# A change to a kernel

A Trainium2 kernel in Tile. Each change is traced through the code before it is run; then its result is given, and at the end why.

## The inputs

From the reference program:

~~~python
kernel_name = 'mk_conv_preact_d2_conv_nchw512_3b9ad1'
~~~

The reference program's inputs, by name, type and shape:

~~~text
x: float32 [8, 512, 48, 48]
L0_conv_Wq: float32 [512, 512]
L0_conv_bq: float32 [512]
L0_conv_Wkv: float32 [1024, 512]
L0_conv_bkv: float32 [1024]
L1_conv_in_proj_w: float32 [4, 512, 128]
L1_conv_conv_w: float32 [4, 256, 4]
L1_conv_conv_b: float32 [4, 256]
L1_conv_x_proj_w: float32 [4, 40, 256]
L1_conv_dt_proj_w: float32 [4, 256, 8]
L1_conv_dt_proj_b: float32 [4, 256]
L1_conv_A_log: float32 [4, 256, 16]
L1_conv_D: float32 [4, 256]
L1_conv_out_proj_w: float32 [4, 128, 256]
~~~

## The kernel

This version passes the check below. Parts that the changes do not touch are left out, as marked.

~~~python
from contextlib import ExitStack
import numpy as np
import concourse.bass as bass
import concourse.tile as tile
from concourse import mybir
from concourse._compat import with_exitstack
F32 = mybir.dt.float32
AF = mybir.ActivationFunctionType
ALU = mybir.AluOpType
AX = mybir.AxisListType
PSUM = bass.MemoryType.PSUM
DRAM = bass.MemoryType.DRAM
P = 128
T = 128
LC = 384
NG = 2
SLOTS = 8
TAIL = 128
BANKS = 6
DEPTH = 3
LEAD = 11
ALONE = 4
BEFORE, PERIOD, DENSE, FIRST = 62, 16, 11, -110
C_ID, C_MASK, C_GRP, C_ALL, C_TRI, C_SEL, C_END = 0, 128, 256, 384, 512, 640, 642
def constants():
    c = np.zeros((P, C_END), np.float32)
    p = np.arange(P)
    c[:, C_ID : C_ID + P] = p[:, None] == p[None, :]
    c[:, C_MASK : C_MASK + P] = p[:, None] <= p[None, :]
    c[:, C_GRP : C_GRP + P] = np.where(p[:, None] // 16 == p[None, :] // 16, 1.0 / 16.0, 0.0)
    same = p[:, None] % 64 == p[None, :] % 64
    c[:, C_ALL : C_ALL + P] = same
    c[:, C_TRI : C_TRI + P] = same & (p[:, None] // 64 <= p[None, :] // 64)
    for e in range(2):
        c[e * 64 : e * 64 + 64, C_SEL + e] = 1.0
    return c
@with_exitstack
def attention_then_mamba_kernel(
# ... lines 39 to 54 left out
):
    nc = tc.nc
    B, _, L = x.shape
    NS = 16
    NC = L // LC
    assert L % LC == 0 and LC % T == 0
    cpool = ctx.enter_context(tc.tile_pool(name="consts", bufs=1))
    wpool = ctx.enter_context(tc.tile_pool(name="weights", bufs=1))
    apool = ctx.enter_context(tc.tile_pool(name="attention", bufs=1))
    mpool = ctx.enter_context(tc.tile_pool(name="mamba", bufs=2))
    small = ctx.enter_context(tc.tile_pool(name="small", bufs=2))
    dpool = ctx.enter_context(tc.tile_pool(name="scratch", bufs=4, space=DRAM))
    ps1 = ctx.enter_context(tc.tile_pool(name="ps1", bufs=1, space=PSUM))
    psx = ctx.enter_context(tc.tile_pool(name="psx", bufs=1, space=PSUM))
    psy = ctx.enter_context(tc.tile_pool(name="psy", bufs=1, space=PSUM))
    cst = cpool.tile([P, C_END], F32, name="cst")
# ... lines 71 to 75 left out
    k_tri = cst[:, C_TRI : C_TRI + P]
    hsel = cst[:, C_SEL : C_SEL + 2]
    pair_sum = k_all[:, 0:64]
    wq_sb = cpool.tile([P, 4, 1536], F32, name="wq_sb")
    bqkv_sb = cpool.tile([P, 12], F32, name="bqkv_sb")
    nc.sync.dma_start(out=bqkv_sb, in_=bqkv)
    def load_projections(o):
        src = wqkv.rearrange("(t p) c -> p t c", p=P)
        for j in range(3):
            cols = slice(j * 512 + o * P, j * 512 + (o + 1) * P)
            nc.sync.dma_start(out=wq_sb[:, :, cols], in_=src[:, :, cols])
    power = cpool.tile([P, 4], F32, name="power")
    nc.gpsimd.memset(power, -0.5)
    dbcs = [cpool.tile([64, LC], F32, name=f"dbc_{i}") for i in range(2)]
    for t in dbcs:
        nc.gpsimd.memset(t[32:64, :], 1.0)
    drs = [cpool.tile([P, 2, 1 + LC], F32, name=f"dr_{i}") for i in range(2)]
    for t in drs:
        nc.gpsimd.memset(t[:, :, 0:1], 0.0)
    spare = [ps1.tile([P, 512], F32, name=f"bank{i}") for i in range(BANKS)]
    class Banks:
        def __init__(self):
            self.held = []
        def __call__(self):
            self.held.append(spare.pop(0))
            return self.held[-1]
        def free(self, n=1):
            for _ in range(n):
                spare.append(self.held.pop(0))
    stores, half_no = [], [0]
    def save(out, in_):
        stores.append((half_no[0], out, in_))
    def flush(every=True):
        while stores and (every or stores[0][0] <= half_no[0] - 2):
            _, o, i = stores.pop(0)
            nc.sync.dma_start(out=o, in_=i)
    def group_norm(stats, n, name, bufs):
        bank = Banks()
        yield "1", 1
        mv = small.tile([P, n, 2], F32, tag=f"mv{n}", name=f"mv_{name}", bufs=1)
        for ct in range(n):
            nc.vector.bn_aggr(mv[:, ct, :], stats[:, ct].rearrange("p c s -> p (c s)"))
        mean_ps = bank()
        nc.tensor.matmul(mean_ps[:, 0:n], grp, mv[:, :, 0], start=True, stop=True)
        yield "1", 0
        gm = small.tile([P, 3, n], F32, tag=f"gm{n}", name=f"gm_{name}", bufs=1)
        nc.vector.tensor_copy(gm[:, 0, :], mean_ps[:, 0:n])
        bank.free()
        nc.vector.tensor_sub(gm[:, 1, :], mv[:, :, 0], gm[:, 0, :])
        nc.vector.tensor_mul(gm[:, 2, :], gm[:, 1, :], gm[:, 1, :])
        nc.vector.tensor_add(gm[:, 2, :], gm[:, 2, :], mv[:, :, 1])
        yield "0", 1
        var_ps = bank()
        nc.tensor.matmul(var_ps[:, 0:n], grp, gm[:, 2, :], start=True, stop=True)
        yield "1", 0
        nc.vector.tensor_scalar_add(gm[:, 2, :], var_ps[:, 0:n], 1e-5)
        bank.free()
        norm = small.tile([P, 3, n], F32, tag=f"norm{n}", name=f"norm_{name}", bufs=bufs)
        nc.gpsimd.tensor_tensor(norm[:, 0, :], gm[:, 2, :], power[:, 0:n], ALU.pow)
# ... lines 135 to 140 left out
        )
        return norm
    norms, xns, x1s, done, ksums = {}, {}, {}, {}, {}
    def statistics(b):
        xv = x[b].rearrange("(t p) l -> p t l", p=P)
        stats = small.tile([P, 4, NC, 6], F32, tag="stats_a", name=f"stats_a{b}", bufs=1)
        if b == 0:
            xs = []
            def load(c):
                t = mpool.tile([P, 4, 1 + LC], F32, tag="u", name=f"xs_{c}", bufs=5)[:, :, 0:LC]
                nc.sync.dma_start(out=t, in_=xv[:, :, c * LC : (c + 1) * LC])
                xs.append(t)
# ... lines 153 to 174 left out
    def piece(b, i):
        ct, c = i // NC, i % NC
        xs = apool.tile([P, LC], F32, tag="xs", name=f"xs_{b}_{i}", bufs=2)
        nc.sync.dma_start(out=xs, in_=x[b][ct * P : (ct + 1) * P, c * LC : (c + 1) * LC])
        return xs
    fetched = {}
    def fetch(m):
        if m == len(parts):
            return
        b, o, c = parts[m]
        if (o, c) == (0, 0):
            xns[b] = dpool.tile([512, L], F32, tag="xn", name=f"xn_{b}", bufs=B)
            x1s[b] = dpool.tile([512, L], F32, tag="x1", name=f"x1_{b}", bufs=B)
        xn = apool.tile([P, 4, LC], F32, tag="xn", name=f"xn_{b}_{o}_{c}", bufs=2)
        src = (x[b] if o == 0 else xns[b]).rearrange("(t p) l -> p t l", p=P)
        nc.sync.dma_start(out=xn, in_=src[:, :, c * LC : (c + 1) * LC])
        fetched[m] = xn
    read, passes = [0], {}
    def chunk(m):
        b, o, c = parts[m]
        n = f"{b}_{o}_{c}"
        bank = Banks()
        NT = LC // T
        cols, tile_rows = slice(c * LC, (c + 1) * LC), slice(o * P, (o + 1) * P)
        subs = [slice(i * T, (i + 1) * T) for i in range(NT)]
        heads_of = [slice(par * 64, par * 64 + 64) for par in range(2)]
        def at(j, gap=1):
            return times[m] + j, gap
        def new(tag, bufs=1, shape=(P, LC)):
            return apool.tile(list(shape), F32, tag=tag, name=f"{tag}_{n}", bufs=bufs)
        def project(j):
            ps = bank()[:, 0:LC]
            for kt in range(4):
                nc.tensor.matmul(
                    ps,
                    wq_sb[:, kt, j * 512 + o * P : j * 512 + (o + 1) * P],
                    xn[:, kt, :],
                    start=(kt == 0),
                    stop=(kt == 3),
                )
            return ps, bqkv_sb[:, j * 4 + o : j * 4 + o + 1]
        def feature(ps, bias):
            ex = new("ex", 2)
            nc.scalar.activation(ex, ps, AF.Exp, bias=bias)
            nc.scalar.activation(ps, ps, AF.Relu, bias=bias)
            return ex
        if o == 0:
            yield at(-4), 0
            while b not in norms or m not in fetched:
                yield "1w", 0
            xn, norm = fetched.pop(m), norms[b]
            for ct in range(4):
                if ct:
# ... lines 228 to 231 left out
                    norm[:, 0, ct : ct + 1],
                    norm[:, 1, ct : ct + 1],
                    ALU.mult,
                    ALU.add,
                )
            save(xns[b].rearrange("(t p) l -> p t l", p=P)[:, :, cols], xn)
        yield at(0), 1
        if o:
            xn = fetched.pop(m)
        if c == 0:
            passes[b, o] = (
                small.tile([P, 4, 64], F32, tag="S", name=f"S_{b}_{o}", bufs=2),
                small.tile([P, 1, NC, 6], F32, tag="stats_m", name=f"stats_m{b}_{o}", bufs=2),
                None
                if o == 3
                else dpool.tile([64, L], F32, tag="ksum", name=f"ksum_{b}_{o}", bufs=3 * B),
# ... lines 248 to 250 left out
        if o:
            before = new("before")
            for h in heads_of:
                nc.sync.dma_start(out=before[h], in_=passes[b, o - 1][2][:, cols])
        qp, qb = project(0)
        yield at(1), 0
        ex = feature(qp, qb)
        yield at(2), 0
        q = new("q", 2)
        nc.vector.scalar_tensor_tensor(q, ex, 1.0, qp, ALU.min, ALU.add)
        bank.free()
        yield at(2, 0), 1
        kp, kb = project(1)
        yield at(3), 0
        ex = feature(kp, kb)
        yield at(4), 0
        k = new("k", 2)
        nc.vector.scalar_tensor_tensor(k, ex, 1.0, kp, ALU.min, ALU.add)
        bank.free()
        yield at(4, 0), 1
        vp, vb = project(2)
        yield at(6), 0
        vT = new("vT")
        nc.scalar.activation(vT, vp, AF.Identity, bias=vb)
        bank.free()
        yield at(7), 1
        kc = bank()[:, 0:LC]
        nc.tensor.matmul(kc, k_tri, k, start=True, stop=(o == 0))
        if o:
            nc.tensor.matmul(kc, ident, before, start=False, stop=True)
        yield at(8), 0
        if ksum is not None:
            kept = new("kept")
            nc.scalar.copy(kept[64:128], kc[64:128])
            save(ksum[:, cols], kept[64:128])
        yield at(9), 0
        pr = new("pr")
        nc.vector.tensor_mul(pr, q, kc)
        bank.free()
        yield at(9, 0), 2
        turned = []
        for src in (k, vT):
            ps = bank()[:, 0:LC].rearrange("p (i t) -> p i t", i=NT)
            for i in range(NT):
                nc.tensor.transpose(ps[:, i, :], src[:, subs[i]], ident)
            turned.append(ps)
        yield at(10), 0
        kl, v = new("kl", 1, (P, NT, P)), new("v", 1, (P, NT, P))
        nc.scalar.copy(kl, turned[0])
        nc.scalar.copy(v, turned[1])
        bank.free(2)
        yield at(11), 1
        more = NT if c + 1 < NC else NT - 1
        ds = bank()[:, 0 : NT * 64].rearrange("p (i d) -> p i d", i=NT)
        for i in range(more):
            for h in heads_of:
                nc.tensor.matmul(ds[h, i, :], kl[:, i, h], v[:, i, h], start=True, stop=True)
        yield at(12), 0
        while read[0] < m:
            yield "1w", 0
        place = range(NT + 1) if c % 2 == 0 else range(NT, -1, -1)
        for i in range(more):
            if c == 0 and i == 0:
                nc.vector.tensor_copy(S[:, place[1], :], ds[:, 0, :])
            else:
                nc.vector.tensor_add(S[:, place[i + 1], :], S[:, place[i], :], ds[:, i, :])
        bank.free()
        yield at(12, 0), 1
        den = bank()[:, 0 : 2 * NT]
        for i in range(NT):
            nc.tensor.matmul(den[:, 2 * i : 2 * i + 2], pr[:, subs[i]], hsel, start=True, stop=True)
        yield at(13), 0
        rd = small.tile([P, 2 * NT], F32, tag="rd", name=f"rd_{n}", bufs=1)
        nc.vector.tensor_scalar_add(rd, den, 1e-10)
        bank.free()
        nc.vector.reciprocal(rd, rd)
        yield at(14), 0
        rdb = new("rdb", 1, (P, 2 * NT, 64))
        nc.scalar.copy(rdb, rd.unsqueeze(2).to_broadcast([P, 2 * NT, 64]))
        yield at(15), 1
        rb = bank()[:, 0:LC].rearrange("p (i t) -> p i t", i=NT)
        for i in range(NT):
            nc.tensor.transpose(
                rb[:, i, :], rdb[:, 2 * i : 2 * i + 2, :].rearrange("p e d -> p (e d)"), ident
            )
        yield at(17), 0
        nc.vector.tensor_mul(q, q, rb.rearrange("p i t -> p (i t)"))
        bank.free()
        xr = new("xr")
        nc.sync.dma_start(out=xr, in_=x[b][tile_rows, cols])
        yield at(18), 2
        scs = [bank()[:, 0:LC].rearrange("p (i t) -> p i t", i=NT) for h in heads_of]
        for i in range(NT):
            for h, sc in zip(heads_of, scs):
                nc.tensor.matmul(sc[:, i, :], k[h, subs[i]], q[h, subs[i]], start=True, stop=True)
        yield at(20), 0
        sms = []
        for par, sc in enumerate(scs):
            sm = new(f"sm{par}", 1, (P, NT, T))
            nc.vector.tensor_mul(sm, sc, mask.unsqueeze(1).to_broadcast([P, NT, T]))
            sms.append(sm)
        bank.free(2)
        yield at(21), 1
        ops = bank()[:, 0:LC]
        for i in range(NT):
            old = c > 0 or i > 0
            for h, sm in zip(heads_of, sms):
                if old:
                    nc.tensor.matmul(
                        ops[h, subs[i]], S[h, place[i], :], q[h, subs[i]], start=True, stop=False
                    )
            for h, sm in zip(heads_of, sms):
                nc.tensor.matmul(ops[h, subs[i]], v[:, i, h], sm[:, i, :], start=not old, stop=True)
        read[0] = m + 1
        yield at(23), 0
        nc.vector.tensor_add(xr, xr, ops)
        bank.free()
        nc.vector.bn_stats(stats[:, 0, c, :], xr)
        save(x1s[b][tile_rows, cols], xr)
        if c + 1 == NC:
            norm = yield from group_norm(stats, 1, f"m{b}_{o}", 8)
            flush()
            done[b, o] = norm
    class Stream:
        def __init__(self, z, samples):
            self.z, self.samples = z, samples
            self.xi = cpool.tile([P, 3 + L], F32, name=f"xi_{z}")
            nc.gpsimd.memset(self.xi[:, 0:3], 0.0)
            self.b = None
            self.block = -1
            self.ready = 0
        def weights(self):
            n, z, s = self.n, self.z, self.s
            wi = wpool.tile([P, 512], F32, tag=f"wi{z}", name=f"wi_{n}")
            nc.sync.dma_start(out=wi, in_=win[s])
            wk = wpool.tile([P, 4, 256], F32, tag=f"wk{z}", name=f"wk_{n}")
            nc.sync.dma_start(
                out=wk.rearrange("p k d -> p (k d)"), in_=wconv[s].to_broadcast([P, 1024])
            )
            wo = wpool.tile([P, 2, P], F32, tag=f"wo{z}", name=f"wo_{n}")
            nc.sync.dma_start(out=wo, in_=wout[s])
            wx = wpool.tile([P, 2, 40], F32, tag=f"wx{z}", name=f"wx_{n}")
            nc.sync.dma_start(out=wx, in_=wxp[s])
            wd = wpool.tile([64, 256], F32, tag=f"wd{z}", name=f"wd_{n}")
            nc.sync.dma_start(out=wd[32:40, :], in_=wdt[s])
            nc.sync.dma_start(out=wd[40:41, :], in_=bdt[s])
            pv = wpool.tile([P, 4], F32, tag=f"pv{z}", name=f"pv_{n}")
            nc.sync.dma_start(out=pv[:, 0:2], in_=bconv[s])
            nc.sync.dma_start(out=pv[:, 2:4], in_=dskip[s])
            av = wpool.tile([P, 4, NS // 2], F32, tag=f"av{z}", name=f"av_{n}")
            nc.sync.dma_start(out=av, in_=alog[s])
            self.w = wi, wk, wo, wx, wd, pv, av
        def scale_weights(self):
            wi, wk, wo, wx, wd, pv, av = self.w
            yield "2", 0
            nc.scalar.activation(av, av, AF.Exp)
            for k in range(4):
                yield "1", 0
                nc.gpsimd.tensor_tensor(wk[:, k, :], wk[:, k, :], wi[:, 0:256], ALU.mult)
            nc.gpsimd.tensor_scalar_mul(av, av, -1.0)
            self.scaled = True
        def move_on(self):
# ... lines 413 to 421 left out
            self.state = small.tile(
                [P, 2, NS // 2, 2], F32, tag=f"state{self.z}", name=f"state_{self.n}", bufs=1
            )
            self.fsum = small.tile([P, NC], F32, tag=f"fsum{self.z}", name=f"fsum_{self.n}", bufs=1)
            self.fm = dpool.tile([P, L], F32, tag="fm", name=f"fm_{self.n}")
# ... lines 427 to 429 left out
        def pass_on(self):
            xi = self.xi
            old = None
            if self.b is not None:
                old = self.b, self.s, self.n, self.fm
                wt = small.tile([P, 4], F32, tag="wt", name=f"wt_{self.n}")
# ... lines 436 to 452 left out
            if not last:
                if self.fresh:
                    self.sums = norm[:, 2, :]
                else:
                    sums = small.tile([P, 2], F32, tag="sums", name=f"sums_{self.n}", bufs=3)
# ... lines 458 to 464 left out
            def loads(c):
                fu = xb = xa = None
                cols = slice(c * LC, (c + 1) * LC)
                if not last:
                    xb = mpool.tile([P, LC], F32, tag="xb", name=f"xb_{self.n}_{c}")
                    nc.sync.dma_start(out=xb, in_=x1s[self.b][s * P : (s + 1) * P, cols])
                if old is not None:
                    fu = mpool.tile([P, LC], F32, tag="fu", name=f"fu_{old[2]}_{c}")
                    nc.sync.dma_start(out=fu, in_=old[3][:, cols])
                    xa = mpool.tile([P, LC], F32, tag="xo", name=f"xo_{old[2]}_{c}")
                    nc.sync.dma_start(out=xa, in_=x1s[old[0]][old[1] * P : (old[1] + 1) * P, cols])
                return fu, xb, xa
            now = loads(0)
            for c in range(NC):
# ... lines 479 to 490 left out
                if old is not None:
                    yield "1", 0
                    if c + 1 < NC:
                        now = loads(c + 1)
                    nc.gpsimd.tensor_tensor(fu, fu, xi[:, icols], ALU.add)
                    yield "1", 0
                    if not last and self.fresh:
                        nc.scalar.activation(xi[:, icols], xb, AF.Identity, **normed)
                    elif not last:
                        nc.gpsimd.tensor_tensor(xi[:, icols], xb, fu, ALU.add)
                    self.ready = c + 1
                    yield "1", 0
                    nc.gpsimd.tensor_tensor(xa, xa, fu, ALU.add)
                    save(out[old[0], old[1] * P : (old[1] + 1) * P, cols], xa)
                else:
                    yield "1", 0
                    if c + 1 < NC:
                        now = loads(c + 1)
                self.ready = c + 1
    class Job:
        def __init__(self, stream, index, start):
            self.stream, self.block, self.c, self.start = stream, index // NC, index % NC, start
            self.B, self.C, self.dr, self.dxr = {}, {}, {}, {}
        def prepare(self):
            st, c = self.stream, self.c
            n = self.n = f"{st.n}_{c}"
            self.w = wi, wk, wo, wx, wd, pv, av = st.w
            self.state, self.fsum, self.fm = st.state, st.fsum, st.fm
            xi, c0 = st.xi, c * LC
            bank = Banks()
            def conv(h):
                xc = bank()[:, 0:LC]
                for k in range(4):
                    nc.tensor.matmul(
                        xc,
                        wk[:, k, h * P : (h + 1) * P],
                        xi[:, c0 + k : c0 + k + LC],
                        start=(k == 0),
                        stop=(k == 3),
                    )
                return xc
            def gate(h):
                zp = bank()[:, 0:LC]
                nc.tensor.matmul(
                    zp,
                    wi[:, 256 + h * P : 256 + (h + 1) * P],
                    xi[:, c0 + 3 : c0 + 3 + LC],
                    start=True,
                    stop=True,
                )
                return zp
            while converting or not st.scaled:
                yield "1w", 0
            converting.append(n)
            yield "1", 1
            xc0 = conv(0)
            yield "2", 2
            xc1 = conv(1)
            zp0 = gate(0)
            yield "1", 0
            xs = self.xs = mpool.tile([P, 2, LC], F32, tag="xs", name=f"xs_{n}")
            sz = self.sz = [
                mpool.tile([P, LC], F32, tag="sz", name=f"sz_{n}_{h}", bufs=5) for h in range(2)
            ]
            ahead(DEPTH + 2)
            nc.scalar.activation(xs[:, 0, :], xc0, AF.Silu, bias=pv[:, 0:1])
            bank.free()
            zp1 = gate(1)
            nc.scalar.activation(xs[:, 1, :], xc1, AF.Silu, bias=pv[:, 1:2])
            nc.scalar.activation(sz[0], zp0, AF.Silu)
            nc.scalar.activation(sz[1], zp1, AF.Silu)
            converting.clear()
            bank.free(3)
            yield "1", 1
            dps = bank()
            for h in range(2):
                nc.tensor.matmul(
                    dps[0:40, 0:LC], wx[:, h, :], xs[:, h, :], start=(h == 0), stop=(h == 1)
                )
            dbc = dbcs[self.start // SLOTS % 2]
            yield "1", 0
            nc.scalar.copy(dbc[0:40, :], dps[0:40, 0:LC])
            bank.free()
            scr = dpool.tile([2 * NS, LC], F32, tag="scr", name=f"scr_{n}")
            save(scr, dbc[0 : 2 * NS, :])
            yield "1", 2
            vps = []
            for h in range(2):
                vp = bank()[:, 0:LC]
                nc.tensor.matmul(
                    vp, wd[32:41, h * P : (h + 1) * P], dbc[32:41, :], start=True, stop=True
                )
                vps.append(vp)
            while spreading:
                yield "1w", 0
            spreading.append(n)
            yield "1", 0
            delta = mpool.tile([P, 2, LC], F32, tag="delta", name=f"delta_{n}", bufs=1)
            ahead(DEPTH + 2)
            for h in range(2):
                nc.scalar.activation(delta[:, h, :], vps[h], AF.Softplus)
            bank.free(2)
            yield "2", 0
            def spread(what):
                s = dpool.tile([256, LC], F32, tag="dscr", name=f"{what}_{n}", bufs=6)
                nc.sync.dma_start(out=s.rearrange("(h p) l -> p h l", h=2), in_=delta)
                return s.rearrange("(h g d) l -> h d g l", h=2, g=2)
            dsrc = spread("dscr")
            src = scr.rearrange("(q i m f) l -> q m i (f l)", q=4, m=2, i=2)
            def pairs(t, rows):
                for i in range(2):
                    nc.sync.dma_start(out=t[i * 64 : i * 64 + 64], in_=rows)
            def steps(h):
                self.dr[h] = drs[h]
                pairs(self.dr[h][:, :, 1 : 1 + LC], dsrc[h])
            def scaled(h):
                self.dxr[h] = mpool.tile([P, 2, LC], F32, tag="dxr", name=f"dxr_{n}_{h}")
                pairs(self.dxr[h], xsrc[h])
            def rows(m, q):
                t = mpool.tile([P, NG, LC], F32, tag="BC"[m], name=f"{'BC'[m]}_{n}_{q}", bufs=4)
                for i in range(2):
                    nc.sync.dma_start(
                        out=t[i * 64 : i * 64 + 64].rearrange("p j l -> p (j l)"),
                        in_=src[q, m, i].partition_broadcast(64),
                    )
                (self.B, self.C)[m][q] = t
            for h in range(2):
                yield "1", 0
                nc.gpsimd.tensor_tensor(delta[:, h, :], delta[:, h, :], xs[:, h, :], ALU.mult)
            first = 2 * self.start
            yield "2", 0
            xsrc = spread("xscr")
            spreading.clear()
            yield first - 7, 0
            flush()
            steps(0)
            rows(0, 0)
# ... lines 628 to 630 left out
            rows(0, 1)
            self.prepared = True
            yield first - 3, 0
            rows(0, 2)
# ... lines 635 to 642 left out
            yield first + 2, 0
            rows(1, 2)
            yield first + 3, 0
            steps(1)
            yield first + 4, 0
            rows(1, 3)
        prepared = closed = False
        def inputs(self, h):
            self.dxp = psx.tile([P, 2, LC - TAIL], F32, tag="dxp", name=f"dxp_{self.n}_{h}")
            nc.scalar.copy(self.dxp, self.dxr[h][:, :, 0 : LC - TAIL])
        def skip(self, h):
            self.yp = yp
            nc.scalar.activation(
                yp[:, 0:LC], self.xs[:, h, :], AF.Copy, scale=self.w[5][:, 2 + h : 3 + h]
            )
        def last_product(self, s):
            shape, cols = [P, NG, 2, TAIL], slice(LC - TAIL, LC)
            u = mpool.tile([P, NG, 2, 1 + LC], F32, tag="u", name=f"u_{self.n}_{s}", bufs=5)
            if self.c:
                h, q = s // 4, s % 4 * NG
                nc.scalar.copy(u[:, :, :, 0], self.state[:, h, q : q + NG, :])
            nc.gpsimd.tensor_tensor(
                u[:, :, :, 1 + LC - TAIL :],
                self.B[s % 4][:, :, cols].unsqueeze(2).to_broadcast(shape),
                self.dxr[s // 4][:, :, cols].unsqueeze(1).to_broadcast(shape),
                ALU.mult,
            )
            return u
        def product(self, s, u):
            shape, cols = [P, NG, 2, LC - TAIL], slice(0, LC - TAIL)
            nc.vector.tensor_mul(
                u[:, :, :, 1 : 1 + LC - TAIL],
                self.B[s % 4][:, :, cols].unsqueeze(2).to_broadcast(shape),
                self.dxp.unsqueeze(1).to_broadcast(shape),
            )
        def decay(self, s, i):
            h, q, j, g = s // 4, s % 4 * NG, i // 2, i % 2
            dA = spare.pop(0)
            cols = slice(0 if self.c else 1, 1 + LC)
            nc.scalar.activation(
                dA[:, cols],
                self.dr[h][:, g, cols],
                AF.Exp,
                scale=self.w[6][:, 2 * h + g, q + j : q + j + 1],
            )
            return dA
        def scan(self, s, i, u, dA):
            j, g = i // 2, i % 2
            cols = slice(0 if self.c else 1, 1 + LC)
            nc.vector.tensor_tensor_scan(
                u[:, j, g, cols],
                dA[:, cols],
                u[:, j, g, cols],
                0.0,
                ALU.mult,
                ALU.add,
            )
            spare.append(dA)
        def weigh(self, s, u):
            h, q = s // 4, s % 4 * NG
            if self.c + 1 < NC:
                nc.gpsimd.tensor_copy(self.state[:, h, q : q + NG, :], u[:, :, :, LC])
            h = u[:, :, :, 1:]
            nc.gpsimd.tensor_tensor(
                h, h, self.C[s % 4].unsqueeze(2).to_broadcast([P, NG, 2, LC]), ALU.mult
            )
        def gather(self, s, u):
            for j in range(NG):
                for g in range(2):
                    nc.tensor.matmul(
                        self.yp[g * 64 : g * 64 + 64, 0:LC],
                        pair_sum,
                        u[:, j, g, 1:],
                        start=False,
                        stop=(s % 4 == 3 and j == NG - 1),
                        skip_group_check=True,
                    )
        def gated(self, h):
            if h == 0:
                self.yz = mpool.tile([P, 2, LC], F32, tag="yz", name=f"yz_{self.n}", bufs=1)
            nc.vector.tensor_mul(self.yz[:, h, :], self.yp[:, 0:LC], self.sz[h])
        def project(self):
            self.bank = Banks()
            self.xm = self.bank()
            for h in range(2):
                nc.tensor.matmul(
                    self.xm[:, 0:LC],
                    self.w[2][:, h, :],
                    self.yz[:, h, :],
                    start=(h == 0),
                    stop=(h == 1),
                )
        def maximum(self):
            c = self.c
            fg = mpool.tile([P, LC], F32, tag="fg", name=f"fg_{self.n}", bufs=1)
            nc.vector.scalar_tensor_tensor(
                fg,
                self.xm[:, 0:LC],
                1.0,
                self.stream.xi[:, 3 + c * LC : 3 + (c + 1) * LC],
                ALU.mult,
                ALU.max,
                accum_out=self.fsum[:, c : c + 1],
            )
            self.bank.free()
            save(self.fm[:, c * LC : (c + 1) * LC], fg)
    yp = psy.tile([P, 512], F32, name="yp")
    nc.tensor.matmul(yp[:, 0:LC], ident, cst[:, 0:LC], start=True, stop=True)
    streams = [Stream(z, list(range(z, B, 2))) for z in range(2)]
    turns = [1, 0, 1, 0, 1, 1, 0, 1, 0, 1, 0, 0]
    total = 4 * NC * (B // 2)
    jobs, count = [], [0, 0]
    while min(count) < total:
        z = 0 if len(jobs) < ALONE else turns[(len(jobs) - ALONE) % len(turns)]
        if count[z] == total:
            z = 1 - z
        jobs.append(Job(streams[z], count[z], len(jobs) * SLOTS))
        count[z] += 1
    slots = SLOTS * len(jobs)
    class Task:
        def __init__(self, gen, start=0, before=None):
            self.gen, self.stages, self.last, self.start = gen, 0, half_no[0], start
            self.before = before
            self.need = next(gen, None)
        def step(self):
            self.stages += 1
            self.last = half_no[0]
            self.need = next(self.gen, None)
        def fits(self):
            before = self.before
            if before is not None and before.need is not None and before.stages < self.stages + 6:
                return False
            return self.need[1] <= len(spare)
        def due(self):
            when = self.need[0]
            if isinstance(when, tuple):
                return half_no[0] >= when[0] and half_no[0] - self.last >= when[1]
            if isinstance(when, int):
                return half_no[0] >= when
            return half_no[0] - self.last >= int(when[0])
        def finish(self):
            while self.need is not None:
                self.step()
    converting, spreading = [], []
    tasks, heads = [], []
    def first_scan(b, o):
        own = [j.start for j in jobs if j.stream is streams[b % 2]]
        return own[(b // 2 * 4 + o) * NC]
    parts, times = [], []
    for b, o in sorted(((b, o) for b in range(B) for o in range(4)), key=lambda t: first_scan(*t)):
        for c in range(NC):
            when = 2 * first_scan(b, o) - BEFORE - (NC - 1 - c) * PERIOD
            times.append(max(when, times[-1] + DENSE) if times else FIRST)
            parts.append((b, o, c))
    def finale(job):
        yield "0", 1
        job.project()
        yield "1", 0
        job.maximum()
        if job.c == NC - 1:
            yield from job.stream.pass_on()
    begun, put, counted = 0, 0, list(range(1, B))
    def begin(latest):
        nonlocal begun, put
        while counted and times[parts.index((counted[0], 0, 0))] - 64 <= half_no[0]:
            tasks.append(Task(statistics(counted.pop(0))))
        while put < len(parts) and times[put] - 6 <= half_no[0]:
            put += 1
            heads.append(Task(chunk(put - 1), before=heads[-1] if heads else None))
        while (
            begun < len(jobs)
            and jobs[begun].start <= latest
            and jobs[begun].stream.block == jobs[begun].block
            and jobs[begun].stream.ready > jobs[begun].c
        ):
            tasks.append(Task(jobs[begun].prepare(), jobs[begun].start))
            begun += 1
    def prune():
        tasks[:] = [t for t in tasks if t.need is not None]
        heads[:] = [t for t in heads if t.need is not None]
    def beside(half):
        half_no[0] = half
        flush(every=False)
        begin(half // 2 + LEAD)
        for t in heads:
            if t.need is not None and t.need[1] == 0 and t.fits() and t.due():
                t.step()
        held = False
        for t in tasks + heads:
            while t.need is not None and t.due():
                if not t.fits() or held and t.need[1]:
                    held = held or t.need[1] > len(spare)
                    break
                t.step()
        prune()
    def hurry(k, ready):
        for _ in range(1000):
            flush()
            begin(k)
            if ready():
                break
            moved = False
            for t in heads + tasks:
                if t.need is not None and t.fits() and (t.start <= k and t in tasks or t.due()):
                    need = t.need
                    t.step()
                    moved = moved or t.need != need or need[0] != "1w"
            if not moved:
                half_no[0] += 1
            prune()
        assert ready()
    def at(k):
        return jobs[k // SLOTS], k % SLOTS
    def apart(k):
        return k % SLOTS == 0 and k > 0 and at(k)[0].c == 0 and at(k)[0].stream is at(k - 1)[0].stream
    us, decays, waiting = {}, [], []
    todo = 0
    primed = set()
    def ahead(n):
        nonlocal todo
        while len(decays) < n and spare and todo < 4 * slots:
            k = todo // 4
            if apart(k) and k not in primed:
                break
            job, s = at(k)
            if not job.prepared or s // 4 not in job.dr:
                break
            decays.append(job.decay(s, todo % 4))
            todo += 1
    def close(k):
        job = at(k)[0]
        while waiting:
            waiting.pop(0)()
        job.gated(1)
        job.closed = True
        tasks.insert(0, Task(finale(job)))
    def prime(k):
        job, s = at(k)
        hurry(k, lambda: job.prepared)
        primed.add(k)
        job.inputs(0)
        for r in range(2):
            us[k + r] = job.last_product(s + r)
        job.product(s, us[k])
        ahead(DEPTH)
    def slot(k):
        job, s = at(k)
        end = k + 1 == slots or apart(k + 1)
        if not end:
            j, r = at(k + 1)
            j.product(r, us[k + 1])
        before = jobs[k // SLOTS - 1] if k >= SLOTS else None
        if s == 2 and before is not None and not before.closed:
            before.gated(1)
            tasks.insert(0, Task(finale(before)))
        elif s == 6:
            job.gated(0)
        beside(2 * k)
        for i in range(4):
            job.scan(s, i, us[k], decays.pop(0))
            if i == 0 and s in (2, 6):
                job.skip(s // 4)
            ahead(DEPTH)
            if i == 1:
                if len(waiting) > 1:
                    waiting.pop(0)()
                if s == 2:
                    job.inputs(1)
                elif s == 6 and k + 2 < slots and not apart(k + 2):
                    j = at(k + 2)[0]
                    if not j.prepared:
                        hurry(k + 2, lambda: j.prepared)
                    j.inputs(0)
                if not end and k + 2 < slots and not apart(k + 2):
                    j, r = at(k + 2)
                    us[k + 2] = j.last_product(r)
                beside(2 * k + 1)
        u = us[k]
        job.weigh(s, u)
        waiting.append(lambda: at(k)[0].gather(s, us.pop(k)))
        if end:
            close(k)
            if k + 1 < slots:
                prime(k + 1)
            else:
                hurry(slots, lambda: not tasks)
                flush()
    with tc.manual_schedule():
        half_no[0] = FIRST - 6
        for st in streams:
            tasks.append(Task(st.pass_on()))
        Task(statistics(0)).finish()
        for half in range(FIRST - 6, 0):
            beside(half)
        prime(0)
# ... lines 938 to 954 left out
):
    import concourse.bacc as bacc
    from concourse.bass_utils import run_bass_kernel_spmd
    def lay(a):
        return np.ascontiguousarray(a)
    def halves(a):
        a = np.asarray(a)
        return lay(np.swapaxes(a.reshape((4, 2, P) + a.shape[2:]), 1, 2))
    x = np.asarray(x)
    B, C, H, W = x.shape
# ... lines 965 to 993 left out
    args = [
        nc.dram_tensor(k, v.shape, mybir.dt.from_np(v.dtype), kind="ExternalInput").ap()
        for k, v in arrays.items()
    ]
    args.append(nc.dram_tensor("out_0", (B, C, H * W), F32, kind="ExternalOutput").ap())
# ... lines 999 to 1003 left out
~~~

## The check

Each version is built for the chip and then run in the instruction-level simulator with its race detector on. The run must end, and the outputs must be finite and agree with the reference within bounds. A version can fail by a data race, a semaphore race, a deadlock, NaN or inf, wrong values, a read of memory that it has not written, or a refusal by the build. The simulator fills memory that was never written with NaN and refuses most reads of bytes that still belong to an earlier tile. Tile gives a tile its slot at its first write; tiles of one tag take their slots in the order in which the code first writes them, while other ready work may be reordered; a deadlock over slots is found when the kernel is built.

## Change 1, to the kernel above

~~~diff
--- before.py
+++ after.py
@@ -20,7 +20,7 @@
 DEPTH = 3
 LEAD = 11
 ALONE = 4
-BEFORE, PERIOD, DENSE, FIRST = 62, 16, 11, -110
+BEFORE, PERIOD, DENSE, FIRST = 67, 16, 11, -116
 C_ID, C_MASK, C_GRP, C_ALL, C_TRI, C_SEL, C_END = 0, 128, 256, 384, 512, 640, 642
 def constants():
     c = np.zeros((P, C_END), np.float32)
@@ -93,15 +93,20 @@
     for t in drs:
         nc.gpsimd.memset(t[:, :, 0:1], 0.0)
     spare = [ps1.tile([P, 512], F32, name=f"bank{i}") for i in range(BANKS)]
+    cooling = {}
+    def free_banks(n):
+        return len(spare) >= n and all(cooling.get(b.name, -1000) < half_no[0] for b in spare[:n])
     class Banks:
         def __init__(self):
             self.held = []
         def __call__(self):
             self.held.append(spare.pop(0))
             return self.held[-1]
-        def free(self, n=1):
+        def free(self, n=1, hot=False):
             for _ in range(n):
-                spare.append(self.held.pop(0))
+                b = self.held.pop(0)
+                cooling[b.name] = half_no[0] if hot else -1000
+                spare.append(b)
     stores, half_no = [], [0]
     def save(out, in_):
         stores.append((half_no[0], out, in_))
@@ -273,21 +278,21 @@
         vT = new("vT")
         nc.scalar.activation(vT, vp, AF.Identity, bias=vb)
         bank.free()
-        yield at(7), 1
+        yield at(6, 0), 1
         kc = bank()[:, 0:LC]
         nc.tensor.matmul(kc, k_tri, k, start=True, stop=(o == 0))
         if o:
             nc.tensor.matmul(kc, ident, before, start=False, stop=True)
-        yield at(8), 0
+        yield at(7), 0
         if ksum is not None:
             kept = new("kept")
             nc.scalar.copy(kept[64:128], kc[64:128])
             save(ksum[:, cols], kept[64:128])
-        yield at(9), 0
+        yield at(8), 0
         pr = new("pr")
         nc.vector.tensor_mul(pr, q, kc)
         bank.free()
-        yield at(9, 0), 2
+        yield at(8, 0), 2
         turned = []
         for src in (k, vT):
             ps = bank()[:, 0:LC].rearrange("p (i t) -> p i t", i=NT)
@@ -299,13 +304,25 @@
         nc.scalar.copy(kl, turned[0])
         nc.scalar.copy(v, turned[1])
         bank.free(2)
-        yield at(11), 1
+        yield at(10, 0), 1
+        den = bank()[:, 0 : 2 * NT]
+        for i in range(NT):
+            nc.tensor.matmul(den[:, 2 * i : 2 * i + 2], pr[:, subs[i]], hsel, start=True, stop=True)
+        yield at(12), 0
+        rd = small.tile([P, 2 * NT], F32, tag="rd", name=f"rd_{n}", bufs=1)
+        nc.vector.tensor_scalar_add(rd, den, 1e-10)
+        bank.free()
+        nc.vector.reciprocal(rd, rd)
+        yield at(12, 0), 1
         more = NT if c + 1 < NC else NT - 1
         ds = bank()[:, 0 : NT * 64].rearrange("p (i d) -> p i d", i=NT)
         for i in range(more):
             for h in heads_of:
                 nc.tensor.matmul(ds[h, i, :], kl[:, i, h], v[:, i, h], start=True, stop=True)
-        yield at(12), 0
+        yield at(13), 0
+        rdb = new("rdb", 1, (P, 2 * NT, 64))
+        nc.scalar.copy(rdb, rd.unsqueeze(2).to_broadcast([P, 2 * NT, 64]))
+        yield at(14), 0
         while read[0] < m:
             yield "1w", 0
         place = range(NT + 1) if c % 2 == 0 else range(NT, -1, -1)
@@ -315,25 +332,13 @@
             else:
                 nc.vector.tensor_add(S[:, place[i + 1], :], S[:, place[i], :], ds[:, i, :])
         bank.free()
-        yield at(12, 0), 1
-        den = bank()[:, 0 : 2 * NT]
-        for i in range(NT):
-            nc.tensor.matmul(den[:, 2 * i : 2 * i + 2], pr[:, subs[i]], hsel, start=True, stop=True)
-        yield at(13), 0
-        rd = small.tile([P, 2 * NT], F32, tag="rd", name=f"rd_{n}", bufs=1)
-        nc.vector.tensor_scalar_add(rd, den, 1e-10)
-        bank.free()
-        nc.vector.reciprocal(rd, rd)
-        yield at(14), 0
-        rdb = new("rdb", 1, (P, 2 * NT, 64))
-        nc.scalar.copy(rdb, rd.unsqueeze(2).to_broadcast([P, 2 * NT, 64]))
-        yield at(15), 1
+        yield at(14, 0), 1
         rb = bank()[:, 0:LC].rearrange("p (i t) -> p i t", i=NT)
         for i in range(NT):
             nc.tensor.transpose(
                 rb[:, i, :], rdb[:, 2 * i : 2 * i + 2, :].rearrange("p e d -> p (e d)"), ident
             )
-        yield at(17), 0
+        yield at(16), 0
         nc.vector.tensor_mul(q, q, rb.rearrange("p i t -> p (i t)"))
         bank.free()
         xr = new("xr")
@@ -350,7 +355,7 @@
             nc.vector.tensor_mul(sm, sc, mask.unsqueeze(1).to_broadcast([P, NT, T]))
             sms.append(sm)
         bank.free(2)
-        yield at(21), 1
+        yield at(22), 1
         ops = bank()[:, 0:LC]
         for i in range(NT):
             old = c > 0 or i > 0
@@ -362,7 +367,7 @@
             for h, sm in zip(heads_of, sms):
                 nc.tensor.matmul(ops[h, subs[i]], v[:, i, h], sm[:, i, :], start=not old, stop=True)
         read[0] = m + 1
-        yield at(23), 0
+        yield at(24), 0
         nc.vector.tensor_add(xr, xr, ops)
         bank.free()
         nc.vector.bn_stats(stats[:, 0, c, :], xr)
@@ -529,51 +534,36 @@
                         stop=(k == 3),
                     )
                 return xc
-            def gate(h):
-                zp = bank()[:, 0:LC]
-                nc.tensor.matmul(
-                    zp,
-                    wi[:, 256 + h * P : 256 + (h + 1) * P],
-                    xi[:, c0 + 3 : c0 + 3 + LC],
-                    start=True,
-                    stop=True,
-                )
-                return zp
+            def at(j, gap=1):
+                return 2 * self.start + j, gap
             while converting or not st.scaled:
                 yield "1w", 0
             converting.append(n)
-            yield "1", 1
+            yield at(-22), 1
             xc0 = conv(0)
-            yield "2", 2
+            yield at(-20), 1
             xc1 = conv(1)
-            zp0 = gate(0)
-            yield "1", 0
+            yield at(-18), 0
             xs = self.xs = mpool.tile([P, 2, LC], F32, tag="xs", name=f"xs_{n}")
-            sz = self.sz = [
-                mpool.tile([P, LC], F32, tag="sz", name=f"sz_{n}_{h}", bufs=5) for h in range(2)
-            ]
             ahead(DEPTH + 2)
             nc.scalar.activation(xs[:, 0, :], xc0, AF.Silu, bias=pv[:, 0:1])
-            bank.free()
-            zp1 = gate(1)
             nc.scalar.activation(xs[:, 1, :], xc1, AF.Silu, bias=pv[:, 1:2])
-            nc.scalar.activation(sz[0], zp0, AF.Silu)
-            nc.scalar.activation(sz[1], zp1, AF.Silu)
+            bank.free(2, hot=True)
             converting.clear()
-            bank.free(3)
-            yield "1", 1
+            tasks.append(Task(self.gates()))
+            yield at(-17), 1
             dps = bank()
             for h in range(2):
                 nc.tensor.matmul(
                     dps[0:40, 0:LC], wx[:, h, :], xs[:, h, :], start=(h == 0), stop=(h == 1)
                 )
             dbc = dbcs[self.start // SLOTS % 2]
-            yield "1", 0
+            yield at(-16), 0
             nc.scalar.copy(dbc[0:40, :], dps[0:40, 0:LC])
             bank.free()
             scr = dpool.tile([2 * NS, LC], F32, tag="scr", name=f"scr_{n}")
             save(scr, dbc[0 : 2 * NS, :])
-            yield "1", 2
+            yield at(-15), 2
             vps = []
             for h in range(2):
                 vp = bank()[:, 0:LC]
@@ -584,13 +574,13 @@
             while spreading:
                 yield "1w", 0
             spreading.append(n)
-            yield "1", 0
+            yield at(-13), 0
             delta = mpool.tile([P, 2, LC], F32, tag="delta", name=f"delta_{n}", bufs=1)
             ahead(DEPTH + 2)
             for h in range(2):
                 nc.scalar.activation(delta[:, h, :], vps[h], AF.Softplus)
-            bank.free(2)
-            yield "2", 0
+            bank.free(2, hot=True)
+            yield at(-11), 0
             def spread(what):
                 s = dpool.tile([256, LC], F32, tag="dscr", name=f"{what}_{n}", bufs=6)
                 nc.sync.dma_start(out=s.rearrange("(h p) l -> p h l", h=2), in_=delta)
@@ -615,10 +605,10 @@
                     )
                 (self.B, self.C)[m][q] = t
             for h in range(2):
-                yield "1", 0
+                yield at(h - 11, h), 0
                 nc.gpsimd.tensor_tensor(delta[:, h, :], delta[:, h, :], xs[:, h, :], ALU.mult)
             first = 2 * self.start
-            yield "2", 0
+            yield at(-8), 0
             xsrc = spread("xscr")
             spreading.clear()
             yield first - 7, 0
@@ -646,6 +636,25 @@
             steps(1)
             yield first + 4, 0
             rows(1, 3)
+        def gates(self):
+            bank, sz, zs = Banks(), [], []
+            yield (2 * self.start - 9, 1), 2
+            for h in range(2):
+                zs.append(bank()[:, 0:LC])
+                nc.tensor.matmul(
+                    zs[h],
+                    self.w[0][:, 256 + h * P : 256 + (h + 1) * P],
+                    self.stream.xi[:, 3 + self.c * LC : 3 + (self.c + 1) * LC],
+                    start=True,
+                    stop=True,
+                )
+            yield (2 * self.start - 7, 1), 0
+            ahead(DEPTH + 2)
+            for h in range(2):
+                sz.append(mpool.tile([P, LC], F32, tag="sz", name=f"sz_{self.n}_{h}", bufs=5))
+                nc.scalar.activation(sz[h], zs[h], AF.Silu)
+            bank.free(2, hot=True)
+            self.sz = sz
         prepared = closed = False
         def inputs(self, h):
             self.dxp = psx.tile([P, 2, LC - TAIL], F32, tag="dxp", name=f"dxp_{self.n}_{h}")
@@ -772,7 +781,7 @@
             before = self.before
             if before is not None and before.need is not None and before.stages < self.stages + 6:
                 return False
-            return self.need[1] <= len(spare)
+            return free_banks(self.need[1])
         def due(self):
             when = self.need[0]
             if isinstance(when, tuple):
@@ -795,7 +804,7 @@
             times.append(max(when, times[-1] + DENSE) if times else FIRST)
             parts.append((b, o, c))
     def finale(job):
-        yield "0", 1
+        yield "1", 1
         job.project()
         yield "1", 0
         job.maximum()
@@ -831,7 +840,7 @@
         for t in tasks + heads:
             while t.need is not None and t.due():
                 if not t.fits() or held and t.need[1]:
-                    held = held or t.need[1] > len(spare)
+                    held = held or not free_banks(t.need[1])
                     break
                 t.step()
         prune()
@@ -892,19 +901,18 @@
             j, r = at(k + 1)
             j.product(r, us[k + 1])
         before = jobs[k // SLOTS - 1] if k >= SLOTS else None
-        if s == 2 and before is not None and not before.closed:
-            before.gated(1)
-            tasks.insert(0, Task(finale(before)))
-        elif s == 6:
-            job.gated(0)
+        turn = s in (2, 6)
         beside(2 * k)
         for i in range(4):
             job.scan(s, i, us[k], decays.pop(0))
-            if i == 0 and s in (2, 6):
-                job.skip(s // 4)
             ahead(DEPTH)
             if i == 1:
-                if len(waiting) > 1:
+                if s == 2 and before is not None and not before.closed:
+                    before.gated(1)
+                    tasks.insert(0, Task(finale(before)))
+                elif s == 6:
+                    job.gated(0)
+                if not turn and len(waiting) > 1:
                     waiting.pop(0)()
                 if s == 2:
                     job.inputs(1)
@@ -917,6 +925,10 @@
                     j, r = at(k + 2)
                     us[k + 2] = j.last_product(r)
                 beside(2 * k + 1)
+        if turn:
+            job.skip(s // 4)
+            if len(waiting) > 1:
+                waiting.pop(0)()
         u = us[k]
         job.weigh(s, u)
         waiting.append(lambda: at(k)[0].gather(s, us.pop(k)))
~~~

### Trace

1. Hunks in order.
- Constants: `BEFORE` 62 to 67, `FIRST` -110 to -116; these move `times`.
- `cooling`, `free_banks`, `free(hot=)`: a bank freed hot does not count as free in the same half.
- `chunk`: kc, pr, den, ds, rdb, rb stages move; `ops` goes from `at(21)` to `at(22)`, the end from 23 to 24. Tags `kl`, `v`, `rdb`, `rd`, `xr` and the banks are touched.
- `prepare`: relative delays become `at(-22)` ... `at(-8)`; `gate` leaves for a new task `gates` (tag `sz`, 2 banks).
- `fits` and `beside` use `free_banks`; `finale` starts a half later.
- `slot`: `gated`, `skip` and the gather in slots 2 and 6 move; `yp` and tag `u` are touched.

2. `yp` order. At s=2 `gated(1)` of the earlier job now comes at i==1. Its last gather (s=7) was popped at s=1, since the list keeps two entries. At s=6 `gated(0)` needs gathers 0..3; 3 is popped at s=5. Then `skip` follows all scans, then gather k-2 (s=0 or 4). So read, overwrite, accumulate stay in that order. ScalarE writes leave `has_written` alone, and the opening matmul on `yp` with `start=True` set it over columns 0..383, so `start=False` adds. After an `apart` boundary `close` drains `waiting`; slot 2 has entries 0 and 1, and pops 0 after `skip`. This order holds.

3. Tag `u`, bufs=5. In slot k with `turn`, `us[k + 2] = j.last_product(r)` is issued while gathers k-2 and k-1 wait. Live: k-2, k-1, k, k+1, k+2, five tiles. Gather k-3 was issued in slot k-1 (s=1 or 5, not a turn). Five slots suffice, with none to spare.

4. `self.sz`. `gates` writes it near 2*start-7; first use is `gated(0)` at slot start+6, half 2*start+12. Tag `sz` has 5 slots: job J's two end at 2*start+20, J+1's are made at 2*start+9, J+2's at 2*start+25. Four are live. If `hurry` steps `gates` early (its start is 0), J's first has already been read, giving five. `xi` and `w[0]` are replaced only in the stream's pass, after the last job's finale, which needs `sz`. Closed by `if job.c == NC - 1: yield from job.stream.pass_on()`.

5. S. `while read[0] < m` still precedes the update; `read[0] = m + 1` is at 22, and the next chunk updates at 11+14=25 or later. `place` is unchanged, and `rd` is made at 12 and read at 13. Closed.

6. Tag `xr`, bufs=1: made at 16, saved at 24, flushed at 26; the next chunk writes at 11+16=27. Closed. `sm` is made at 20 and read at 22, the next at 31. `q` and `k` have two slots and are read last at 22; the chunk two later writes at 24.

7. Tag `v`, bufs=1. Written at `at(10)` by `nc.scalar.copy(v, turned[1])`, last read by `ops` at `at(22)`. With spacing `DENSE` = 11 the next chunk's copy comes at 21, one half before the last read. Does the old code differ? There both fell in half 21: the first loop of `beside` steps heads with need 0, so the copy went first, and ops followed within the same half. The copy then waits on PE's later ops, which is harmless as long as nothing between them on PE needs ScalarE work behind the copy. The new window includes the rest of half 21 and every task of half 22, since `for t in tasks + heads` puts tasks first.

8. Does the stage limit stop this copy? It asks `before.stages >= self.stages + 6`. The copy is about the 13th yield and ops about the 23rd, so the earlier chunk is about ten stages ahead. The copy fits.

9. What runs in that window? `prepare` issues the Silu activations at 2*start-18 and the `dps` matmul, which reads `xs`, at 2*start-17. If the copy is in half -18 for job 0, ScalarE gets the v copy (first loop), then Silu (tasks). In half -17 PE gets `dps` (tasks), then ops (heads).

10. Times. The first is -116, then max(when, last+11). NC is `L // LC`, with `LC = 384`. For six chunks per pass: pass (0,0) has when = -67-(5-c)*16, giving -116, -105, -94, -83, -72, -61. Stream 1 starts at job 4, half 64: when = -3-(5-c)*16, so -83 at c=0, and the times run -50, -39, -28, -17, -6, 5. Chunk 8 starts at -28 and copies v in half -18; chunk 7 starts at -39 and runs ops in half -17. That is exactly the window of job 0, whose start is 0.

11. Is job 0 on time? Chunk 5 ends at -61+24=-37, the group norm takes about three halves, and `pass_on` then fills xi in steps of a half or so, with parts left out. Conv at -22 is reachable. Banks: `dps` asks for one; those freed hot in -18 pass in -17 by `cooling.get(b.name, -1000) < half_no[0]`.

12. The cycle. The v copy (ScalarE) waits for the slot of chunk 7's v, released only after chunk 7's ops. Those ops sit behind `dps` on PE. `dps` reads xs from Silu, and Silu sits behind the v copy on ScalarE. The Trainium skill gives ScalarE a strict FIFO and PE matmuls in program order; under `tc.manual_schedule()` the issue order is the code's. The circle closes, and no line breaks it. In the old code ops would be issued in the same half as the copy, before the next half's `dps`.

13. The same shape arises for the dbc copy at -16 with `vp` matmuls at -15, and for other dense pairs, so it does not hang on one number alone. With a small enough NC the early chunks would be spaced about 16 and their window would vanish; `FIRST` being later than the natural time suggests a dense start.

14. Other points. `b.name` is read off a tile made with `name=`; the printed lines do not settle the attribute. The new operands are legal: GpSimd touches no PSUM, and one PSUM input per VectorE op stays.

15. Weighing. Values and lifetimes elsewhere hold. The one fault followed to an end is the slot wait over tag `v` against PE and ScalarE order, which the build would find. It depends on NC and on the manual order being kept. The forecast is a deadlock.

Verdict before the run: it deadlocks (chance of passing: 36 in 100).

### Result

The version deadlocked.

~~~text
DeadlockException: Deadlock detected!
Tile v_1_0_2_1153 (needed by I-1155, InstTensorCopy from kernel.py::305) is waiting for a slot of tag 'v' of pool 'attention' (bufs=1); all of that tag's slots are held by v_1_0_1_1039.
If the tiles on a line above must be live at the same time, raise bufs= for their tag or give some of them another tag.
  line 1011, in kernel: with tile.TileContext(nc) as tc:
~~~

## Trying a fix

Steps 7 and 12 found this fault. The message's v_1_0_2 is step 10's chunk 8 and v_1_0_1 its chunk 7, sharing tag 'v' at bufs=1. The repair must let `nc.scalar.copy(v, turned[1])` proceed before the earlier `ops`; a second slot does so and moves no stage.

~~~diff
--- before.py
+++ after.py
@@ -301,5 +301,5 @@
             turned.append(ps)
         yield at(10), 0
-        kl, v = new("kl", 1, (P, NT, P)), new("v", 1, (P, NT, P))
+        kl, v = new("kl", 1, (P, NT, P)), new("v", 2, (P, NT, P))
         nc.scalar.copy(kl, turned[0])
         nc.scalar.copy(v, turned[1])
~~~

With two slots, a chunk's `v` waits only for the `ops` of the chunk two before: issued at 22, against a copy at 22 + 10 = 32. Issue order stays as it was, since no stage consults slot counts. The cost is 3 * 128 * 4 = 1536 bytes per partition. With six chunks per pass the printed SBUF tiles come to roughly 208,000 bytes of about 212,900, so it likely fits, but left-out tiles may matter. Another slot wait could also be hidden. Chance of passing: 76 in 100.

The patched version deadlocked.

~~~text
DeadlockException: Deadlock detected!
Tile q_0_1_0_1740 (needed by I-1741, InstTensorScalarPtr from kernel.py::265) is waiting for a slot of tag 'q' of pool 'attention' (bufs=2); all of that tag's slots are held by q_1_0_4_1330, q_1_0_5_1528.
If the tiles on a line above must be live at the same time, raise bufs= for their tag or give some of them another tag.
  line 1011, in kernel: with tile.TileContext(nc) as tc:
~~~

### A second try, on top of the first

The wait on `v` is gone; one it hid shows. The line at 265 gives q_0_1_0 a slot while q_1_0_4 and q_1_0_5 hold both. With six chunks per pass, likely from the first message, these start at 16, -6 and 5. The `q` write is due at 18, the `ops` of 1_0_4 at 16, so a delay inverts them. Lacking banks, tightened by `free_banks` and `at(22)`, likely delay it. The stage limit cannot help: chunks with `o == 0` take extra stages. A chunk must start after the `ops` two before, claiming no bank meanwhile; this covers `q`, `k` and `v`. Tag `xr` has the same slip: after late `ops`, its one-slot load can precede the previous chunk's deferred store on the same queue. Loading at 20 mends that without more SBUF.

~~~diff
--- before.py
+++ after.py
@@ -242,4 +242,6 @@
             save(xns[b].rearrange("(t p) l -> p t l", p=P)[:, :, cols], xn)
         yield at(0), 1
+        while read[0] < m - 1:
+            yield "1w", 1
         if o:
             xn = fetched.pop(m)
@@ -342,6 +344,4 @@
         nc.vector.tensor_mul(q, q, rb.rearrange("p i t -> p (i t)"))
         bank.free()
-        xr = new("xr")
-        nc.sync.dma_start(out=xr, in_=x[b][tile_rows, cols])
         yield at(18), 2
         scs = [bank()[:, 0:LC].rearrange("p (i t) -> p i t", i=NT) for h in heads_of]
@@ -350,4 +350,6 @@
                 nc.tensor.matmul(sc[:, i, :], k[h, subs[i]], q[h, subs[i]], start=True, stop=True)
         yield at(20), 0
+        xr = new("xr")
+        nc.sync.dma_start(out=xr, in_=x[b][tile_rows, cols])
         sms = []
         for par, sc in enumerate(scs):
~~~

Once `read[0]` reaches m - 1, the last reads of `q`, `k` and `v` two chunks before are already issued. At dense spacing those `ops` fall in half 22 - 22 = 0, and the older head steps first, so an undelayed chunk does not wait. The wait retains a one-bank need but holds none. The `xr` load then follows the flush. Polls raise `stages`, late chunks start later, and another slot inversion, perhaps among left-out lines, may remain. Chance of passing: 66 in 100.

The patched version passed the check.

The slot inversions over `v` and `q` are gone; the patched version was not run on a chip. The lost overlap is a late chunk's start. The bank shortage is a guess; the names in the second message bear out six chunks. "The repair must let" the `v` copy go first is too strong: a copy issued after the earlier `ops` would serve as well. "must start" is too strong: a guard before the `q` write also orders it. When the `q` write is tested, the `+ 6` limit guarantees a lead of only 11 stages over two chunks, since each test is made before its own step, while `ops` lies 20 stages past the `q` write even without the added stages of `o == 0`. No run tested the `xr` move alone.

## Why change 1 failed

A slot must come free before its next tile is written, as the messages show. With in-order queues, which the Trainium skill's PSUM page gives, a write issued before the old tile's last read is safe only if neither that read nor anything it waits for sits behind the write. Before the change, the `v` copy and `ops` were due in one half, so the next half's matmuls came behind `ops`.

`q` needs a second rule: a margin in planned halves is no ordering. `at` gives only an earliest half, and a bank need can delay `ops` further while the `q` write, which needs none, goes on. The change cut the planned margin over two chunks from 24 - 21 = 3 halves to 24 - 22 = 2. Testing `read[0]` orders the write after the actual `ops`, however late they are.

On a chip. The build stops while the instructions are being ordered, so no program exists and nothing reaches a chip.

The trace in hindsight. The forecast of a deadlock was right, and steps 7, 9, 10 and 12 decided it. Step 15 says "Values and lifetimes elsewhere hold", which the second run refutes: `q` had a slot fault too. Step 6 had compared planned halves only, "the chunk two later writes at 24", and called the tags safe without allowing for late `ops`. It also says "`q` and `k` have two slots and are read last at 22"; `k` is last read by the score matmuls at 18.

Step 11 says "Conv at -22 is reachable"; `begin` first admits job 0 at half -22 and `at(-22)` has gap 1, so -21 is the earliest. Silu at -18 still holds.

Step 10 guessed NC = 6, which the tile names fit, and step 11 leaned on `pass_on`, partly left out. Step 14's doubt over `b.name` closes, since the patched version keeps it and passes.

To carry over. When a last read is moved later, or a first write earlier, in a hand-staggered pipeline, compare the read's stage with the next first write that reuses the slot, and list what other tasks issue on both engines between the two. Where several slots leave a margin, ask what can delay the read but not the write: planned times order nothing unless a test enforces them.
